# A change to a kernel

A Trainium2 kernel in raw Bass. Each change is traced through the code before it is run; then its result is given, and at the end why.

## The inputs

The reference program's inputs, by name, type and shape:

~~~text
L0_attn_x: float32 [1, 2048, 128]
L0_attn_W_in_o: float32 [128, 512]
L0_attn_b_in_o: float32 [512]
L0_attn_W_out_o: float32 [256, 128]
L0_attn_b_out_o: float32 [128]
L0_attn_W_in_i: float32 [256, 512]
L0_attn_conv_w: float32 [256, 4]
L0_attn_conv_b: float32 [256]
L0_attn_W_xp: float32 [256, 160]
L0_attn_W_dt: float32 [128, 256]
L0_attn_b_dt: float32 [256]
L0_attn_A_log: float32 [256, 16]
L0_attn_D_skip: float32 [256]
L0_attn_W_out_i: float32 [256, 256]
L0_ffn_ln1_w: float32 [128]
L0_ffn_ln1_b: float32 [128]
L0_ffn_q_w: float32 [128, 128]
L0_ffn_q_b: float32 [128]
L0_ffn_k_w: float32 [128, 128]
L0_ffn_k_b: float32 [128]
L0_ffn_v_w: float32 [128, 128]
L0_ffn_v_b: float32 [128]
L0_ffn_o_w: float32 [128, 128]
L0_ffn_o_b: float32 [128]
L0_ffn_ln2_w: float32 [128]
L0_ffn_ln2_b: float32 [128]
L0_ffn_router_w: float32 [128, 16]
L0_ffn_fc1_w: float32 [16, 128, 512]
L0_ffn_fc1_b: float32 [16, 512]
L0_ffn_fc2_w: float32 [16, 512, 128]
L0_ffn_fc2_b: float32 [16, 128]
L1_attn_Wq: float32 [128, 128]
L1_attn_Wk: float32 [128, 128]
L1_attn_Wv: float32 [128, 128]
L1_attn_Wo: float32 [128, 128]
L1_ffn_router_w: float32 [8, 128]
L1_ffn_experts_bias: float32 [8]
L1_ffn_w1: float32 [8, 128, 256]
L1_ffn_w3: float32 [8, 128, 256]
L1_ffn_w2: float32 [8, 256, 128]
L1_ffn_sw1: float32 [1, 128, 256]
L1_ffn_sw3: float32 [1, 128, 256]
L1_ffn_sw2: float32 [1, 256, 128]
~~~

## The kernel

This version passes the check below. Parts that the changes do not touch are left out, as marked.

~~~python
from contextlib import ExitStack
import concourse.bass as bass
from concourse import mybir
ALU = mybir.AluOpType
ACT = mybir.ActivationFunctionType
AX = mybir.AxisListType
F32 = mybir.dt.float32
BF16 = mybir.dt.bfloat16
I32 = mybir.dt.int32
P = 128
T = 2048
D = 128
NT = T // P
CW = 512
NC = T // CW
# ... lines 16 to 20 left out
NEG = -3.0e38
NH = 16
HD = D // NH
SCORE_SCALE = HD ** -0.5
ROWS = 9 * HD
# ... lines 26 to 30 left out
def program(nc, a, out):
    with ExitStack() as ctx:
        ctx.enter_context(nc.allow_non_contiguous_dma(reason="small per-channel vectors"))
        def sb(name, shape, dt=F32):
            return ctx.enter_context(nc.sbuf_tensor(name, shape, dt))
        def sem(name):
            return ctx.enter_context(nc.semaphore(name))
        arena = sb("arena", [P, 18, T])
        extra = sb("extra", [P, 4112])
        psum_a = ctx.enter_context(nc.psum_tensor("psum_a", [P, T], F32))
        psum_b = ctx.enter_context(nc.psum_tensor("psum_b", [P, T], F32))
        psum_ab = [psum_a, psum_b]
        def slot(i):
            return arena[:, i, :]
        def pair(i):
            return arena[:, i:i + 2, :]
        def tiled(ap):
            return ap.rearrange("p (t d) -> p t d", d=D)
        ident = sb("ident", [P, P])
        ident_bf = sb("ident_bf", [P, P], BF16)
        ones_bf = sb("ones_bf", [P, P], BF16)
        tri_bf = sb("tri_bf", [P, P], BF16)
        mask_q = sb("mask_q", [P, 2 * CW], BF16)
# ... lines 54 to 59 stand in the diff
        w_dt = sb("w_dt", [P, DI])
        w_out_i = sb("w_out_i", [P, NM, DI])
        w_turned = sb("w_turned", [P, 2 * DI])
        w_xz = sb("w_xz", [P, 2 * DI])
        b_xz = sb("b_xz", [P, 2 * NM])
        w_delta = sb("w_delta", [P, NM, DI])
        w_out_o = sb("w_out_o", [P, NM, D])
        vec = sb("vec", [P, 64])
# ... lines 68 to 71 left out
        a_neg = sb("a_neg", [P, NM, NS])
        rows = sb("rows", [P, 5, D])
        b_out_row, v_b_row, o_b_row, ln2_w, ln2_b = (rows[:, i, :] for i in range(5))
        w_att = [sb(f"w_att{i}", [P, 4, D]) for i in range(2)]
        w_raw = sb("w_raw", [P, 4, D])
        stats = sb("stats", [P, NT, 6])
        meanvar = sb("meanvar", [P, NT, 2])
        spread = sb("spread", [P, NT])
        scale_of, shift_of = sb("scale_of", [P, 2, NT]), sb("shift_of", [P, 2, NT])
        ln1_b_wide = sb("ln1_b_wide", [P, P])
        att_bias = sb("att_bias", [P, 2 + D])
        carry = sb("carry", [P, NM, NS])
# ... lines 84 to 86 left out
        consts_zeroed = sem("consts_zeroed")
        consts_ready = sem("consts_ready")
# ... lines 89 to 92 left out
        def dve_link(e, ins):
            counts["dve"] += 1
            ins.then_inc(dve_step, 1)
            e.wait_ge(dve_step, counts["dve"])
# ... lines 97 to 105 left out
        xn, xT = slot(1), slot(2)
# ... lines 107 to 162 left out
        x1_ready, out_ready = sem("x1_ready"), sem("out_ready")
        ln1_b_widened, w_scaled = sem("ln1_b_widened"), sem("w_scaled")
        def mamba_loads(e):
            x_rows = a["L0_attn_x"].rearrange("b (t p) d -> p (b t) d", p=P)
            e.dma_start(tiled(x_tok)[:, 0:4, :], x_rows[:, 0:4, :]).then_inc(x_loaded[0], 16)
            early = [
# ... lines 169 to 172 left out
            for dst, src in early:
                e.dma_start(dst, src).then_inc(early_loaded, 16)
            e.dma_start(tiled(x_tok)[:, 4:NT, :], x_rows[:, 4:NT, :]).then_inc(x_loaded[1], 16)
# ... lines 176 to 187 left out
            for dst, src in loads:
                e.dma_start(dst, src).then_inc(mamba_weights_loaded, 16)
# ... lines 190 to 193 left out
        def constants_pool(e):
            e.memset(ident[:, :], 0.0).then_inc(consts_zeroed, 1)
            e.wait_ge(consts_zeroed, 1)
            e.affine_select(out=ident[:, :], in_=ident[:, :], compare_op=ALU.not_equal, fill=1.0, base=0,
                            pattern=[[-1, P]], channel_multiplier=1).then_inc(consts_ready, 1)
            e.memset(xm[:, :, 0:3], 0.0).then_inc(consts_ready, 1)
            for m, v in ((ident_bf[:, :], 0.0), (mask_q[:, :], 0.0), (tri_bf[:, :], 1.0), (mask_k[:, :], 0.0), (select[:, :, :], 0.0),
                         (sum_groups[:, :], 0.0), (ones_bf[:, :], 1.0)):
                e.memset(m, v).then_inc(consts_zeroed, 1)
            e.wait_ge(consts_zeroed, 8)
            e.affine_select(out=ident_bf[:, :], in_=ident_bf[:, :], compare_op=ALU.not_equal, fill=1.0, base=0,
                            pattern=[[-1, P]], channel_multiplier=1).then_inc(consts_ready, 1)
            e.affine_select(out=mask_q[:, 2 * CW - P:], in_=mask_q[:, 2 * CW - P:], compare_op=ALU.is_ge, fill=NEG, base=0,
                            pattern=[[-1, P]], channel_multiplier=1).then_inc(consts_ready, 1)
            e.affine_select(out=tri_bf[:, :], in_=tri_bf[:, :], compare_op=ALU.is_ge, fill=0.0, base=0,
                            pattern=[[1, P]], channel_multiplier=-1).then_inc(consts_ready, 1)
            e.affine_select(out=mask_k[:, :], in_=mask_k[:, :], compare_op=ALU.is_ge, fill=NEG, base=0,
                            pattern=[[1, P]], channel_multiplier=-1).then_inc(consts_ready, 1)
            for g in range(3):
                e.wait_ge(consts_ready, 6 + g)
                e.affine_select(out=select[32 * g:32 * g + 32, :, :], in_=select[32 * g:32 * g + 32, :, :],
                                compare_op=ALU.not_equal, fill=1.0, base=0,
                                pattern=[[-1, 2 * NS], [0, P]], channel_multiplier=1).then_inc(consts_ready, 1)
            for g in range(4):
                e.wait_ge(consts_ready, 9 + g)
# ... lines 219 to 224 stand in the diff
            e.tensor_copy(ln1_b_wide[:, :], ln1_b.to_broadcast([P, P])).then_inc(ln1_b_widened, 1)
            for c in range(NC):
                cols = slice(c * CW, (c + 1) * CW)
                e.wait_ge(piece_freed, PIECE["bc", c] + 1)
# ... lines 229 to 237 left out
            e.tensor_tensor(tiled(x_tok), tiled(x_tok), b_out_row.unsqueeze(1).to_broadcast([P, NT, D]), ALU.add).then_inc(x_scaled, 1)
            e.wait_ge(piece_filled, PIECE["att_bias"] + 1)
            e.tensor_tensor(w_att[0][:, 0:3, :], w_att[0][:, 0:3, :], ln1_w.unsqueeze(2).to_broadcast([P, 3, D]), ALU.mult).then_inc(w_scaled, 1)
# ... lines 241 to 247 left out
        def mamba_sync(e):
            e.wait_ge(piece_freed, PIECE["bc", NC - 1] + 1)
            e.dma_start(c_dram[:, :], arena[NS:2 * NS, 4, :]).then_inc(c_stored, 16)
            e.wait_ge(c_stored, 16)
            e.wait_ge(conv_done, NM * NC)
            for step in range(STEPS):
# ... lines 254 to 256 left out
                e.dma_start(c_rows[step % NCB], c_dram[n:n + 1, h * HALF:(h + 1) * HALF].to_broadcast([P, HALF])).then_inc(c_loaded[step % NCB], 16)
# ... lines 258 to 261 left out
        def mamba_pe(e):
            e.wait_ge(consts_ready, IDENT_READY)
# ... lines 264 to 270 left out
            def turn(n, blocks):
                ps = piece(n)
# ... lines 273 to 275 left out
            for n, what in enumerate(PIECE_ORDER):
# ... lines 277 to 284 left out
                elif kind == "b_xz":
                    ps = piece(n)
# ... lines 287 to 292 left out
                elif kind in ("xm", "z"):
                    e.wait_ge(piece_freed, PIECE["xT", c] + 1)
                    half = 0 if kind == "xm" else DI
                    product(piece(n), [w_xz[:, half + m * P:half + (m + 1) * P]], [xT[:, cols]]).then_inc(piece_filled, 1)
                elif kind == "att_bias":
                    e.wait_ge(attention_weights_loaded, 16 * ATT_LOADS)
                    e.wait_ge(ln1_b_widened, 1)
                    ps = piece(n)
                    for j in range(2):
                        e.matmul(ps[:, j:j + 1], w_att[0][:, j, :], ln1_b, start=True, stop=True)
                    e.matmul(ps[:, 2:2 + D], ln1_b_wide[:, :], w_att[0][:, 2, :], start=True, stop=True).then_inc(piece_filled, 1)
                elif kind == "gate":
                    product(piece(n), [w_in_o[:, DI + m * P:DI + (m + 1) * P]], [xT[:, cols]]).then_inc(piece_filled, 1)
# ... lines 306 to 308 left out
                elif kind == "w_delta":
                    e.wait_ge(piece_freed, PIECE["xp_turn"] + 1)
                    ps = piece(n)
# ... lines 312 to 339 left out
            e.wait_ge(consts_ready, CONSTS)
# ... lines 341 to 347 left out
        def mamba_act(e):
# ... lines 349 to 351 left out
            def read(n, dst, func, bias=None, m=P, width=CW):
                e.wait_ge(piece_filled, n + 1)
                if bias is None:
                    e.activation(dst, bank(n)[0:m, 0:width], func).then_inc(piece_freed, 1)
                else:
                    e.activation(dst, bank(n)[0:m, 0:width], func, bias=bias).then_inc(piece_freed, 1)
# ... lines 358 to 411 left out
            def decay(step, m, dst, done):
                h, n = step // NS, step % NS
                e.wait_ge(delta_ready, 2 * h + 2)
                e.activation(dst, delta[:, m, h * HALF:(h + 1) * HALF], ACT.Exp, scale=a_neg[:, m, n:n + 1]).then_inc(done, 1)
            decay(0, 0, dA0, dA0_ready)
            decay(0, 1, dA1[0], dA1_ready)
            for step in range(STEPS):
# ... lines 419 to 424 left out
                if step < NS:
                    e.wait_ge(scan_done, 2 * step + 2)
                    e.activation(carry[:, :, step:step + 1], hs[step % 2][:, :, HALF - 1:HALF], ACT.Copy).then_inc(carry_saved, 1)
        def mamba_dve(e):
# ... lines 429 to 449 left out
            e.wait_ge(consts_ready, PAD_READY)
# ... lines 451 to 523 left out
        SCORES, DIAGONAL, FULL = [], {}, {}
# ... lines 525 to 541 left out
        ND, NF = 2, 4
        def tail(i):
            return (i % 4 + 1) * P
        def max_piece(*reads):
            at, products, taken = 0, [], []
            for i, c in reads:
                width = CW if c < i // 4 else tail(i)
# ... lines 549 to 552 left out
        MAX_PIECES = [max_piece((1, 0), (5, 1)), max_piece((9, 2), (13, 3))]
# ... lines 554 to 556 left out
        NB = 4
        NMAX = len(MAX_PIECES)
        AHEAD_MAX = 17
        SUM_SLOT, TURN_SLOT = 8, 14
        def step_order(first=False, turns=False, maxima=True, early=True, scores=True):
# ... lines 562 to 565 left out
            order = []
# ... lines 567 to 569 left out
            if maxima:
                queue.insert(min(found + 2, len(queue)), ("maxrow", 0, 1))
            total = sum(vector_time(x) for x in queue)
            done = 0
            for t in range(NSC):
                p = t + LOOK
                if p < NSC or scores:
                    order.append(("scores", p % NSC, p // NSC))
                while queue and done < total * (t + 1) / (NSC if early else 3 * NSC // 5):
                    done += vector_time(queue[0])
                    order.append(queue.pop(0))
                if turns and t == SUM_SLOT:
                    order.append(("sum", 0, 0))
                if turns and t == TURN_SLOT:
                    order.append(("turn", 0, 0))
                for n in range(NS_H):
                    if SET_SLOT[n] == t:
                        order.append(("context", n, 0))
            return order + queue
        def ring_of(order):
            return [x for x in order if x[0] in ("max", "maxrow", "sum", "turn")]
        PAIRS = NH // 2
        ORDERS = {"first": [step_order(), step_order()],
                  "mid": [step_order(turns=True), step_order()],
                  "last": [step_order(turns=True, early=False), step_order(maxima=False, early=False, scores=False)]}
# ... lines 595 to 602 stand in the diff
            return START + {"first": 0, "mid": LEN_RING["first"], "last": LEN_RING["first"]}[kind] + b * len(RINGS[kind][0])
        def first_piece(kind, pair, b):
            at = ring_start(kind, b)
            return at if kind == "first" else at + (pair - 1) * LEN_RING["mid"]
        def phase(kind, b):
            return ring_start(kind, b) % NB
        def summed(pair_after, kind):
            return first_piece(kind, pair_after, 0) + [x[0] for x in RINGS[kind][0]].index("sum") + 1
        LAST_SUM = first_piece("last", PAIRS - 1, 1) + len(RINGS["last"][1])
        masking = sem("masking")
        chunk_scaled = sem("chunk_scaled")
        MAMBA_VARS, MAMBA_CHUNKS = 2, NC
        def prologue_order(L):
            order = [("oi", 0)] if L == 0 else []
            for r in range(NC + 1):
                if L == 0 and r < NC:
                    order.append(("ot", r))
                if L == 0 and r + 1 < NC:
                    order.append(("oi", r + 1))
                if L == 0 and r > 0:
# ... lines 623 to 630 stand in the diff
        def attention(L, x_in, norm, w_cols, wt_raw):
            s = Attention()
            s.filled = sem(f"att{L}_filled")
            s.xT_read = sem(f"att{L}_xT_read")
            s.qkv_read = sem(f"att{L}_qkv_read")
            s.qk_split = sem(f"att{L}_qk_split")
            s.parts_stored = sem(f"att{L}_parts_stored")
            s.ring_filled = sem(f"att{L}_ring_filled")
            s.ring_freed = sem(f"att{L}_ring_freed")
# ... lines 640 to 651 left out
            s.masking = masking
# ... lines 653 to 655 left out
            s.m_loaded = [sem(f"att{L}_m_loaded{b}") for b in range(2)]
            s.e_loaded = [sem(f"att{L}_e_loaded{b}") for b in range(2)]
            s.maxrow_loaded = [sem(f"att{L}_maxrow_loaded{b}") for b in range(2)]
            s.q_dram = nc.dram_tensor(f"q_parts{L}", [NH, 3, HD, T], BF16).ap()
# ... lines 660 to 669 stand in the diff
            s.ctx, s.ctxT = slot(11), slot(3)
            s.ek, s.mq, s.mk, s.eq = (slot(12 + i).bitcast(BF16).rearrange("p (b n) -> p b n", b=2) for i in range(4))
            s.pt_diagonal = [slot(4), slot(5)]
            s.pt_full = [slot(6), slot(7), slot(16), slot(17)]
# ... lines 674 to 677 left out
            s.unread = extra[:, 1024:2048].bitcast(BF16).rearrange("p (b n) -> p b n", b=NB)
            s.mpart = extra[:, 2048:2112].rearrange("p (t c) -> p t c", c=NC)
            s.mneg = extra[:, 2112:2128]
            s.mrest = extra[:, 2128:2144]
            s.mparts = extra[:, 2320:2384].bitcast(BF16)
# ... lines 683 to 685 left out
            s.wt_raw = wt_raw
            s.L = L
            s.norm = norm
            return s
# ... lines 690 to 696 stand in the diff
                if what == "ctx":
                    for t in tiles:
                        i = e.transpose(psum_a[:, t], s.ctx[:, t], ident[:, :])
                elif what == "out":
                    e.wait_ge(s.ctx_read, c + 1)
                    for t in tiles:
                        i = e.matmul(psum_b[:, t], s.ctxT[:, t], s.w[:, 3, :], start=True, stop=True)
                elif what == "rows":
                    e.wait_ge(chunk_normed, MAMBA_CHUNKS + NC * (2 * s.L + 1) + c + 1)
                    for t in tiles:
                        i = e.transpose(psum_a[:, t], rows[:, t], ident[:, :])
                else:
# ... lines 709 to 711 left out
                    logits(c)
                    continue
                i.then_inc(s.filled, 1)
        def tail_act(e, s, x, rows, rowsT, rows_read, affine_ready, after_second=None):
            for c in range(NC):
                e.wait_ge(s.filled, tail_at(s, "ctx", c))
                e.activation(s.ctxT[:, c * CW:(c + 1) * CW], psum_a[:, c * CW:(c + 1) * CW], ACT.Copy).then_inc(s.ctx_read, 1)
            def scaled(c):
                at = NC * (2 * s.L + 1) + c + 1
                e.wait_ge(chunk_var, MAMBA_VARS + at)
                e.activation(scale_of[:, 0, 4 * c:4 * c + 4], scale_of[:, 0, 4 * c:4 * c + 4], ACT.Sqrt).then_inc(chunk_std, 1)
                e.wait_ge(chunk_scaled, at)
# ... lines 724 to 727 left out
            def turned(c):
                e.wait_ge(s.filled, tail_at(s, "rows", c))
                e.activation(rowsT[:, c * CW:(c + 1) * CW], psum_a[:, c * CW:(c + 1) * CW], ACT.Copy).then_inc(rows_read, 1)
# ... lines 731 to 738 left out
        def tail_dve(e, s, x, residual, rows, added, affine_ready):
            def affine(c):
                chunk = tiled(rows)[:, 4 * c:4 * c + 4, :]
                e.wait_ge(affine_ready, c + 1)
                dve_link(e, e.tensor_tensor(chunk, chunk, ln2_w.unsqueeze(1).to_broadcast([P, 4, D]), ALU.mult))
                e.tensor_tensor(chunk, chunk, ln2_b.unsqueeze(1).to_broadcast([P, 4, D]), ALU.add).then_inc(chunk_normed, 1)
            for c in range(NC):
                cols, tiles = slice(c * CW, (c + 1) * CW), slice(4 * c, 4 * c + 4)
                at = NC * (2 * s.L + 1) + c + 1
                e.wait_ge(s.filled, tail_at(s, "out", c))
                e.tensor_tensor(x[:, cols], psum_b[:, cols], residual[:, cols], ALU.add).then_inc(added, 1)
# ... lines 750 to 757 left out
                e.wait_ge(chunk_std, MAMBA_VARS + at)
                dve_link(e, e.reciprocal(scale_of[:, 0, tiles], scale_of[:, 0, tiles]))
                e.scalar_tensor_tensor(shift_of[:, 0, tiles], meanvar[:, tiles, 0], -1.0, scale_of[:, 0, tiles], ALU.mult, ALU.mult).then_inc(chunk_scaled, 1)
                if affine_ready is not None and c:
                    affine(c - 1)
            if affine_ready is not None:
# ... lines 764 to 769 stand in the diff
        def probabilities(s, b, kind, quad, k, width):
            pt = s.pt_diagonal[quad % ND] if kind == "diagonal" else s.pt_full[(2 * b + quad) % NF]
            return pt[:, (k + 1) * CW - width:(k + 1) * CW]
        DIAGONAL_PARTS = [(0, 0, 192, CW), (1, 1, 192, CW), (2, 2, 256, CW), (3, 3, 384, CW), (3, 0, 0, 192), (2, 1, 128, 192)]
# ... lines 774 to 779 left out
        def ones_column(b):
            return b * (HD + 1) + HD
        def att_sync(e, s):
            for c in range(NC):
                cols = slice(c * CW, (c + 1) * CW)
                e.wait_ge(s.qk_split, c + 1)
                for i in range(3):
                    e.dma_start(s.q_dram[:, i, :, cols], s.parts[:, 0, i, cols]).then_inc(s.parts_stored, 16)
                for i in range(5):
                    e.dma_start(s.k_dram[:, i, :, cols], s.parts[:, 1, i % 3, cols]).then_inc(s.parts_stored, 16)
            e.wait_ge(s.parts_stored, 8 * NC * 16)
            e.wait_ge(s.pool_set, 1)
            def load(q, k, h, b, done):
                for r in range(3):
                    e.dma_start(q[24 * r:24 * r + 24, b, :],
                                s.q_dram[bass.ds(h, 1), :, :, :].rearrange("a i d t -> (a i d) t")).then_inc(done, 16)
                    e.dma_start(k[24 * r:24 * r + 24, b, :],
                                s.k_dram[bass.ds(h, 1), r:r + 3, :, :].rearrange("a i d t -> (a i d) t")).then_inc(done, 16)
            def maxrow(h, b):
# ... lines 799 to 801 left out
                e.dma_start(s.eq[ROWS:ROWS + 3, b, :], s.m_dram[b, :, :].rearrange("(i t) p -> i (t p)", i=3)).then_inc(s.maxrow_loaded[b], 16)
            def step(h, b, load_max=True):
                e.wait_ge(s.context_done, NS_H * (h + 1))
                load(s.eq, s.ek, h + 1, 1 - b, s.e_loaded[1 - b])
# ... lines 806 to 813 stand in the diff
            with e.Fori(0, NH // 2 - 2) as i:
                step(2 * i, 0)
                step(2 * i + 1, 1)
            for h in range(NH - 4, NH - 1):
                step(h, h % 2, load_max=h + 3 < NH)
        def att_pool(e, s):
            e.wait_ge(s.filled, s.at["oi", NC - 1] if s.L == 0 else s.at["xT", 0])
            e.memset(s.ek[64:ROWS + 3, :, :], 1.0).then_inc(s.pool_set, 1)
# ... lines 822 to 826 left out
            e.wait_ge(s.v_read, NC)
            def stage(h, b):
                e.tensor_copy(s.vs[:, b, :, ones_column(b) - HD:ones_column(b)], tiled(s.v)[:, :, bass.ds(h * HD, HD)]).then_inc(s.value_staged, 1)
            e.wait_ge(s.qk_split, NC)
            e.memset(arena[:, 4:6, :], 0.0).then_inc(s.pool_set, 1)
            stage(0, 0)
            stage(1, 1)
            if s.L == 0:
                e.wait_ge(h_scaled, 1)
                e.tensor_tensor(tiled(hidden), tiled(hidden), wide(o_b_row), ALU.add).then_inc(h_biased, 1)
# ... lines 837 to 860 left out
        def att_pe(e, s):
            if s.L == 1:
                e.wait_ge(y_exp_ready, E0)
# ... lines 864 to 869 stand in the diff
                if what == "oi":
                    e.wait_ge(yg_ready, 1 + c // 2)
                    if c:
                        e.wait_ge(out_ready, c)
                    else:
                        e.wait_ge(dBu_done, STEPS)
# ... lines 876 to 885 stand in the diff
                elif what == "xT":
                    e.wait_ge(chunk_normed, MAMBA_CHUNKS + NC * 2 * s.L + c + 1)
                    if c:
                        e.wait_ge(s.xT_read, c)
                    for t in tiles:
                        i = e.transpose(psum_a[:, 3 * CW + t.start:3 * CW + t.stop], s.xn[:, c * CW + t.start:c * CW + t.stop], ident[:, :])
# ... lines 892 to 899 stand in the diff
                    e.wait_ge(s.xT_read, c + 1)
                    if c:
                        e.wait_ge(s.qkv_read, c)
                    elif s.L == 0:
                        e.wait_ge(w_scaled, 1)
                    else:
                        e.wait_ge(s.weights_read, 1)
                    i = e.matmul(psum_b[:, n * CW:(n + 1) * CW], s.w[:, n, :], s.xT[:, cols], start=True, stop=True)
# ... lines 908 to 913 stand in the diff
                e.wait_ge(s.ring_freed, at - NB + 1)
            def ring_piece(h, b, n, x):
                ps, kind, k = ring(n), x[0], x[1]
                if kind == "max":
                    for i, c, width, at in MAX_PIECES[k][0]:
                        m = e.matmul(ps[:, at:at + width], s.mq[0:ROWS, b, i * P:(i + 1) * P], s.mk[0:ROWS, b, c * CW:c * CW + width],
                                     start=True, stop=True)
                else:
                    e.wait_ge(s.maxrow_split, h + 1)
                    m = e.transpose(ps[:, 0:64].bitcast(BF16), s.mparts[:, :], ident_bf[:, :])
                m.then_inc(s.ring_filled, 1)
            def scores(h, b, p):
                c, blocks, kind, quad = SCORES[p]
                e.wait_ge(s.exp_done, NSC * h + p + 1)
                for j, k, width, at in blocks:
                    m = e.matmul(score_bank(p)[:, at:at + width], s.ek[0:ROWS + 3, b, j * P:(j + 1) * P],
                                 s.eq[0:ROWS + 3, b, (c + 1) * CW - width:(c + 1) * CW], start=True, stop=(kind == "full"))
                    if kind == "diagonal":
                        m = e.matmul(score_bank(p)[:, at:at + P], ident_bf[:, :], mask_k[:, :], start=False, stop=True)
# ... lines 933 to 955 left out
            def turn(n, sum_number):
                e.wait_ge(s.ring_freed, sum_number)
# ... lines 958 to 960 left out
            def step(kind, pair, b):
                h, idx = 2 * pair + b, 0
                for what, k, ahead in ORDERS[kind][b]:
                    if what == "scores":
# ... lines 965 to 968 left out
                    elif what == "context":
                        if k == 0:
                            e.wait_ge(s.value_staged, h + 1)
# ... lines 972 to 978 stand in the diff
                        elif what == "turn":
                            turn(phase(kind, b) + idx, summed(pair, kind))
# ... lines 981 to 987 stand in the diff
                ring_wait(AHEAD + n)
                ring_piece(ahead - 1, ahead - 1, AHEAD + n, (kind, k))
            e.wait_ge(s.e_loaded[0], 96)
# ... lines 991 to 1004 left out
            e.wait_ge(s.ring_freed, LAST_SUM + 2)
        def att_act(e, s):
            if s.wt_raw is not None:
                e.wait_ge(s.weights_turned, 1)
                e.activation(s.w[:, :, :].rearrange("p a n -> p (a n)"), psum_b[:, 0:4 * P], ACT.Copy).then_inc(s.weights_read, 1)
            def normalize(c):
                rows = 2 - s.L
                tiles = slice(4 * c, 4 * c + 4)
                e.wait_ge(chunk_var, MAMBA_VARS + NC * 2 * s.L + c + 1)
                e.activation(scale_of[:, 0:rows, tiles], scale_of[:, 0:rows, tiles], ACT.Sqrt).then_inc(chunk_std, 1)
# ... lines 1015 to 1019 left out
            def turned(c):
                e.wait_ge(s.filled, s.at["xT", c])
                e.activation(s.xT[:, c * CW:(c + 1) * CW], psum_a[:, 3 * CW:4 * CW], ACT.Copy).then_inc(s.xT_read, 1)
            def queries_keys(c):
                cols = slice(c * CW, (c + 1) * CW)
                if c >= 2:
                    e.wait_ge(s.qk_split, c - 1)
                for n, (what, scale, bias) in enumerate((("q", SCORE_SCALE, q_b_scaled), ("k", 1.0, k_b))):
                    e.wait_ge(s.filled, s.at[what, c])
                    for dst in (s.full[:, c % 2, n, :], s.parts[:, n, 0, cols]):
                        if s.L == 0:
                            i = e.activation(dst, psum_b[:, n * CW:(n + 1) * CW], ACT.Identity, scale=scale, bias=bias)
# ... lines 1032 to 1037 stand in the diff
                        normalize(r)
                    if r > 0:
# ... lines 1040 to 1045 stand in the diff
                i.then_inc(h_scaled, 1)
            else:
                for c in range(NC):
                    normalize(c)
# ... lines 1050 to 1056 stand in the diff
            e.wait_ge(s.pool_set, 5)
            e.sem_inc(s.context_read, 1)
            def read_context(kind, pair, b, c):
                e.wait_ge(s.context_done, sets_done(2 * pair + b, CHUNK_SET[c]))
                if kind != "first":
                    e.wait_ge(s.add_done, NC * (pair - 1) + c + 1)
                e.activation(s.oe[b][:, c, :], context_bank, ACT.Copy).then_inc(s.context_read, 1)
            def exp_piece(h, b, p):
                c, blocks, kind, quad = SCORES[p]
                e.wait_ge(s.scores_filled, NSC * h + p + 1)
                if blocks[0][1] == 0:
                    before, per = (quad - ND, NC) if kind == "diagonal" else (quad - NF, NC * (NC - 1) // 2)
                    e.wait_ge(s.context_done, sets_done(h if before >= 0 else h - 1, SET_OF[kind, before % per]))
                for j, k, width, at in blocks:
                    m = e.activation(probabilities(s, b, kind, quad, k, width), score_bank(p)[:, at:at + width], ACT.Exp)
# ... lines 1072 to 1090 left out
        def att_dve(e, s):
            def gated_out(c):
                e.wait_ge(s.filled, s.at["oi", c])
                e.tensor_tensor(out_i[:, c % 2, :, :], psum_a[:, 0:2 * CW].rearrange("p (m n) -> p m n", m=NM),
                                arena[:, 5:7, c * CW:(c + 1) * CW], ALU.mult).then_inc(out_ready, 1)
            def statistics(c):
                cols = slice(c * CW, (c + 1) * CW)
                if s.L == 0:
                    if c == 0:
                        e.wait_ge(x_scaled, 1)
                    e.wait_ge(s.filled, s.at["ot", c])
                    e.tensor_tensor(x1[:, cols], psum_a[:, 2 * CW:3 * CW], x_tok[:, cols], ALU.add).then_inc(x1_ready, 1)
                    e.wait_ge(x1_ready, c + 1)
                else:
                    e.wait_ge(gathered[c], 16 * 2 * 4)
                    for k in range(2):
                        for t in range(4 * c, 4 * c + 4):
                            i = e.scalar_tensor_tensor(x2[:, t * D:(t + 1) * D], got[k][:, t * D:(t + 1) * D], gates[:, t, k:k + 1],
                                                       x2[:, t * D:(t + 1) * D], ALU.mult, ALU.add)
                        dve_link(e, i)
                tiles = slice(4 * c, 4 * c + 4)
                for t in range(4 * c, 4 * c + 4):
                    i = e.bn_stats(stats[:, t, :], s.x[:, t * D:(t + 1) * D])
                dve_link(e, i)
                for t in range(4 * c, 4 * c + 4):
                    i = e.bn_aggr(meanvar[:, t, :], stats[:, t, :])
                dve_link(e, i)
                if s.L == 0:
                    e.tensor_scalar(scale_of[:, 1, tiles], meanvar[:, tiles, 1], EPS, None, ALU.add)
                    i = e.tensor_scalar(scale_of[:, 0, tiles], meanvar[:, tiles, 1], 1.0 + EPS, EPS * EPS, ALU.mult, ALU.add)
                else:
                    i = e.tensor_scalar(scale_of[:, 0, tiles], meanvar[:, tiles, 1], EPS, None, ALU.add)
                i.then_inc(chunk_var, 1)
            def scales(c):
                tiles = slice(4 * c, 4 * c + 4)
                e.wait_ge(chunk_std, MAMBA_VARS + NC * 2 * s.L + c + 1)
                dve_link(e, e.reciprocal(scale_of[:, 0:2 - s.L, tiles], scale_of[:, 0:2 - s.L, tiles]))
                for j in range(2 - s.L):
                    i = e.scalar_tensor_tensor(shift_of[:, j, tiles], meanvar[:, tiles, 0], -1.0, scale_of[:, j, tiles], ALU.mult, ALU.mult)
                i.then_inc(chunk_scaled, 1)
            def split(c):
                cols = slice(c * CW, (c + 1) * CW)
                e.wait_ge(s.qkv_read, c + 1)
                if c:
                    e.wait_ge(s.qk_split, c)
                dve_link(e, e.tensor_tensor(s.rest, s.full[:, c % 2, :, :], s.parts[:, :, 0, cols], ALU.subtract))
                dve_link(e, e.tensor_copy(s.parts[:, :, 1, cols], s.rest))
# ... lines 1138 to 1145 stand in the diff
                    if r < NC:
                        statistics(r)
                        scales(r)
                    if r + 1 < NC:
                        gated_out(r + 1)
# ... lines 1151 to 1163 stand in the diff
                e.wait_ge(s.split_step, 4 * h + k + 1)
            def ring_read(pair, b, n, number, x):
# ... lines 1166 to 1181 stand in the diff
                        link(h, 1, e.tensor_copy(s.mparts[:, 0:16], s.mneg))
                        link(h, 2, e.tensor_tensor(s.mrest, s.mneg, s.mparts[:, 0:16], ALU.subtract))
                        link(h, 3, e.tensor_copy(s.mparts[:, 16:32], s.mrest))
                        e.tensor_tensor(s.mparts[:, 32:48], s.mrest, s.mparts[:, 16:32], ALU.subtract).then_inc(s.maxrow_split, 1)
                else:
                    e.tensor_copy(s.mrow[:, (b + 1) % 2, :], ps[0:48, 0:64].bitcast(BF16)).then_inc(s.maxrow_turned, 1)
                    e.wait_ge(s.maxrow_turned, h + 1)
                    e.sem_inc(s.ring_freed, 1)
            def sum_read(n, number):
                e.wait_ge(s.ring_filled, number + 1)
                e.tensor_copy(s.sum_turned, ring(n)[:, 0:CW]).then_inc(s.ring_freed, 1)
            def turn_read(pair, n, number):
                e.wait_ge(s.ring_filled, number + 1)
                got = ring(n)[:, 0:CW].rearrange("p (t c k) -> p c t k", t=4, c=NC)
                e.reciprocal(s.recip, got[:, :, :, 0:2 * (HD + 1)].rearrange("p c t (g j) -> p c t g j", g=2)[:, :, :, :, HD]).then_inc(s.recip_ready, 1)
                e.wait_ge(s.recip_ready, pair + 1)
                for g in range(2):
                    m = e.tensor_tensor(s.ctx.rearrange("p (c t d) -> p c t d", c=NC, d=D)[:, :, :, bass.ds(2 * pair * HD + g * HD, HD)],
                                        got[:, :, :, g * (HD + 1):g * (HD + 1) + HD],
                                        s.recip[:, :, :, g].unsqueeze(3).to_broadcast([P, NC, 4, HD]), ALU.mult)
                m.then_inc(s.ring_freed, 1)
            def step(kind, pair, b):
                for idx, x in enumerate(RINGS[kind][b]):
# ... lines 1205 to 1228 left out
        def attention_loads(e):
# ... lines 1230 to 1233 left out
            for dst, src in ((q_b, "q_b"), (k_b, "k_b"), (ln1_w, "ln1_w"), (ln1_b, "ln1_b")):
                e.dma_start(dst, a[f"L0_ffn_{src}"].rearrange("(p a) -> p a", a=1)).then_inc(attention_weights_loaded, 16)
            for dst, src in ((v_b_row, "v_b"), (o_b_row, "o_b"), (ln2_w, "ln2_w"), (ln2_b, "ln2_b")):
                e.dma_start(dst, row_of(a[f"L0_ffn_{src}"])).then_inc(attention_weights_loaded, 16)
# ... lines 1238 to 1275 left out
        logits, expert_ids, spare, spare2, probs = (by_expert(cut(256 * i, 256)) for i in range(5))
        picks = cut(1280, 512).rearrange("p (t s e) -> p t s e", s=2, e=E0)
        picks_bf = cut(1792, 256).bitcast(BF16)
        place = cut(2048, 512).rearrange("p (t s e) -> p t s e", s=2, e=E0)
        before = cut(2560, 512).rearrange("p (t s e) -> p t s e", s=2, e=E0)
        largest, second, index, total, = (cut(3072 + 16 * i, 16) for i in range(4))
# ... lines 1282 to 1353 left out
        def moe0_pe(e):
            def logits(c):
# ... lines 1356 to 1365 left out
            e.matmul(psum_a[:, CW:2 * CW], ones_bf[:, :], picks_bf, start=True, stop=True).then_inc(places_filled, 1)
# ... lines 1367 to 1403 left out
        def moe0_act(e):
            tail_act(e, att0, hidden2, xt, xtT, xtT_read, xt_scaled)
            e.wait_ge(logits_filled, 1)
            e.activation(fc1_b, psum_b[:, CW:CW + E0 * KF], ACT.Copy).then_inc(fc1_b_read, 1)
# ... lines 1408 to 1419 left out
        def moe0_dve(e):
# ... lines 1421 to 1431 left out
            e.tensor_tensor(probs, logits, wide_e(largest), ALU.subtract).then_inc(shifted_ready, 1)
# ... lines 1433 to 1474 left out
            def outputs(x):
# ... lines 1476 to 1479 left out
                e.tensor_tensor(y_exp[:, b, :, :], psum_ab[b][:, 3 * CW:3 * CW + CAP].rearrange("p (s d) -> p s d", d=D),
                                fc2_b[:, x:x + 1, :].to_broadcast([P, ST, D]), ALU.add).then_inc(y_exp_ready, 1)
# ... lines 1482 to 1535 left out
        def moe1_pe(e):
            def logits(c):
                if c == 0:
                    e.wait_ge(moe1_loaded, 32)
                    e.transpose(psum_b[:, CW:CW + E1], router1_raw, ident[0:E1, 0:E1]).then_inc(router1_turned, 1)
# ... lines 1541 to 1547 left out
            def gate_up(c, b, u, first):
                ps = psum_ab[c % 2]
# ... lines 1550 to 1594 left out
        def moe1_act(e):
            def router1():
                e.wait_ge(router1_turned, 1)
                e.activation(router1_w, psum_b[:, CW:CW + E1], ACT.Copy).then_inc(router1_read, 1)
# ... lines 1599 to 1658 left out
        def _(e):
# ... lines 1660 to 1667 left out
            for c in range(NC):
                e.wait_ge(unit_added, UNITS - NC + c + 1)
                e.dma_start(out.rearrange("b (t p) d -> p (b t) d", p=P)[:, 4 * c:4 * c + 4, :],
                            tiled(x3)[:, 4 * c:4 * c + 4, :]).then_inc(out_stored, 16)
# ... lines 1672 to 1674 left out
        def _(e):
            constants_pool(e)
            e.wait_ge(consts_ready, CONSTS)
# ... lines 1678 to 1684 left out
        def _(e):
# ... lines 1686 to 1691 left out
        def _(e):
# ... lines 1693 to 1698 left out
        def _(e):
# ... lines 1700 to 1730 left out
~~~

## The check

Each version is built for the chip and then run in the instruction-level simulator with its race detector on. The run must end, and the outputs must be finite and agree with the reference within bounds. A version can fail by a data race, a semaphore race, a deadlock, NaN or inf, wrong values, a read of memory that it has not written, or a refusal by the build. The simulator fills memory that was never written with NaN and refuses most reads of bytes that still belong to an earlier tile. The race detector takes semaphore waits and drains, with what follows from them, as order. Queue order serves between TensorE's matmuls and transposes, except in the row-tile case below; on another engine it does not order a compute instruction's write after an earlier compute instruction's read, whatever the distance. It also counts as data races, when nothing orders them, two engines on one PSUM bank and 32-partition quadrant, reads included; two matmuls from different row tiles of one tiling mode into one bank and quadrant; and two Pool instructions in which different Q7 cores both read or both write the same 16 partitions, the cores being counted from each operand's start partition. A wait on an engine's compute instruction covers its earlier compute instructions. Most reads of SBUF or PSUM bytes last written under another tensor's name are refused, padding included.

## Change 1, to the kernel above

~~~diff
--- before.py
+++ after.py
@@ -54,6 +54,7 @@
         mask_k = sb("mask_k", [P, P], BF16)
         select = sb("select", [96, 2 * NS, P], BF16)
         sum_groups = sb("sum_groups", [P, 32])
+        spread_rows = sb("spread_rows", [HD, 2, 3, 9 * HD], BF16)
         w_in_o = sb("w_in_o", [P, 2 * DI])
         w_in_i = sb("w_in_i", [P, NM, 2 * DI])
         w_xp = sb("w_xp", [P, NM, P + 2 * NS])
@@ -219,6 +220,14 @@
                 e.affine_select(out=sum_groups[32 * g:32 * g + 32, :], in_=sum_groups[32 * g:32 * g + 32, :],
                                 compare_op=ALU.not_equal, fill=1.0, base=0,
                                 pattern=[[-1, 32]], channel_multiplier=1).then_inc(consts_ready, 1)
+            e.memset(spread_rows[:, :, :, :], 0.0).then_inc(consts_zeroed, 1)
+            e.wait_ge(consts_zeroed, 9)
+            blocks = spread_rows[:, :, :, :].rearrange("p w i (r j d) -> p w i r j d", r=3, d=HD)
+            for w in range(2):
+                for i in range(3):
+                    e.tensor_copy(blocks[:, 0, i, i, :, :] if w == 0 else blocks[:, 1, i, :, i, :],
+                                  ident_bf[0:HD, 0:HD].unsqueeze(1).to_broadcast([HD, 3, HD])).then_inc(consts_ready, 1)
+        SPREADS = 19
         IDENT_READY, PAD_READY, CONSTS = 1, 2, 13
         def mamba_pool(e):
             e.wait_ge(attention_weights_loaded, 16 * ATT_LOADS)
@@ -595,8 +604,23 @@
         RINGS = {kind: [ring_of(order) for order in orders] for kind, orders in ORDERS.items()}
         LEN_RING = {kind: sum(len(ring) for ring in rings) for kind, rings in RINGS.items()}
         assert LEN_RING["mid"] % NB == 0
-        FIRST_RING = ([("max", n, 1) for n in range(NMAX)] + [("max", n, 2) for n in range(2)] + [("maxrow", 0, 1)]
+        def chunk_needed(n):
+            return max(i // 4 for i, _, _, _ in MAX_PIECES[n][0])
+        BY_CHUNK = [[n for n in range(NMAX) if chunk_needed(n) == c] for c in range(NC)]
+        def early_work(c):
+            rows_of = [[("rows", w, r) for w in range(2)] for r in range(NC)]
+            pieces = [("max", n, c) for n in BY_CHUNK[c]]
+            return rows_of[c] + (pieces if c < NC - 2 else pieces[:4] + rows_of[NC - 1] + pieces[4:])
+        EARLY_PARTS = [early_work(c) for c in range(NC - 1)]
+        EARLY = [x for part in EARLY_PARTS for x in part]
+        FIRST_RING = ([("max", n, 1) for n in BY_CHUNK[NC - 1]] + [("max", n, 2) for n in range(2)] + [("maxrow", 0, 1)]
                       + [("max", n, 2) for n in range(2, AHEAD_MAX)])
+        assert FIRST_RING[len(BY_CHUNK[NC - 1]) - 1] == ("max", NMAX - 1, 1)
+        early_filled, early_freed, rows_made = sem("early_filled"), sem("early_freed"), sem("rows_made")
+        def early_count(L, kind, at):
+            return sum(x[0] == kind for x in L * EARLY + EARLY[:at])
+        def early_at(L, x):
+            return L * len(EARLY) + EARLY.index(x) + 1
         AHEAD = NB
         START = AHEAD + len(FIRST_RING)
         def ring_start(kind, b):
@@ -623,8 +647,12 @@
                     order += [("q", r - 1), ("k", r - 1), ("v", r - 1)]
                 if r < NC:
                     order.append(("xT", r))
+                if L == 0 and r >= 2:
+                    order.append(("early", r - 2))
                 if L == 1 and r < NC:
                     order += [("q", r), ("k", r), ("v", r)]
+                    if r > 0:
+                        order.append(("early", r - 1))
             return order
         class Attention:
             pass
@@ -660,10 +688,11 @@
             s.k_dram = nc.dram_tensor(f"k_parts{L}", [NH, 5, HD, T], BF16).ap()
             s.m_dram = nc.dram_tensor(f"max_rows{L}", [2, 3 * QT, P], BF16).ap()
             s.order = prologue_order(L)
-            s.at = {x: n + 1 for n, x in enumerate(s.order)}
+            s.steps = [x for x in s.order if x[0] != "early"]
+            s.at = {x: n + 1 for n, x in enumerate(s.steps)}
             s.v_read = sem(f"att{L}_v_read")
             s.x, s.xn, s.xT = slot(1), x_in, slot(3)
-            s.parts = arena[:, 14:18, :].rearrange("p a n -> p (a n)").bitcast(BF16).rearrange("p (w i n) -> p w i n", w=2, i=4)
+            s.parts = arena[:, 15:18, :].rearrange("p a n -> p (a n)").bitcast(BF16).rearrange("p (w i n) -> p w i n", w=2, i=3)
             s.full = slot(4).rearrange("p (b w n) -> p b w n", b=2, w=2)
             s.rest = slot(7)[:, 0:2 * CW].rearrange("p (w n) -> p w n", w=2)
             s.v = slot(10)
@@ -690,7 +719,7 @@
         TAIL = [("ctx", 0), ("ctx", 1), ("out", 0), ("ctx", 2), ("out", 1), ("ctx", 3), ("out", 2), ("out", 3), ("rows", 0), ("rows", 1),
                 ("logits", 0), ("rows", 2), ("logits", 1), ("rows", 3), ("logits", 2), ("logits", 3)]
         def tail_at(s, what, c):
-            return len(s.order) + [x for x in TAIL if x[0] != "logits"].index((what, c)) + 1
+            return len(s.steps) + [x for x in TAIL if x[0] != "logits"].index((what, c)) + 1
         def tail_pe(e, s, rows, rows_read, added, logits):
             for what, c in TAIL:
                 tiles = [slice(t * P, (t + 1) * P) for t in range(4 * c, 4 * c + 4)]
@@ -764,6 +793,8 @@
                 affine(NC - 1)
         def ring(n):
             return psum_b[:, n % NB * CW:(n % NB + 1) * CW]
+        def early_bank(at):
+            return psum_b[:, (2 + at % 2) * CW:(3 + at % 2) * CW]
         context_bank = psum_a[:, 3 * CW:4 * CW]
         def score_bank(p):
             return psum_a[:, (p % LOOK) * CW:(p % LOOK + 1) * CW]
@@ -806,8 +837,8 @@
                 maxrow(h + 1, 1 - b)
                 if load_max:
                     load(s.mq, s.mk, h + 3, 1 - b, s.m_loaded[1 - b])
-            load(s.mq, s.mk, 0, 0, s.m_loaded[0])
             load(s.mq, s.mk, 1, 1, s.m_loaded[1])
+            e.wait_ge(rows_made, early_count(s.L, "rows", len(EARLY)))
             load(s.eq, s.ek, 0, 0, s.e_loaded[0])
             maxrow(0, 0)
             load(s.mq, s.mk, 2, 0, s.m_loaded[0])
@@ -864,6 +895,25 @@
                 for i in range(4):
                     t = e.transpose(psum_b[:, i * P:(i + 1) * P], s.wt_raw[:, i, :], ident[:, :])
                 t.then_inc(s.weights_turned, 1)
+            def early_piece(x):
+                kind, k, c = x
+                at = EARLY.index(x)
+                if at >= 2:
+                    before = EARLY[at - 2][0]
+                    e.wait_ge(rows_made if before == "rows" else early_freed, early_count(s.L, before, at - 1))
+                if kind == "rows":
+                    e.wait_ge(s.qk_split, c + 1)
+                    e.wait_ge(consts_ready, SPREADS)
+                    for i in range(3):
+                        m = e.matmul(early_bank(at)[0:ROWS, :], spread_rows[0:HD, k, i, :], s.parts[0:HD, k, i, c * CW:(c + 1) * CW],
+                                     start=(i == 0), stop=(i == 2))
+                    m.then_inc(early_filled, 1)
+                else:
+                    e.wait_ge(rows_made, s.L * 2 * NC + 2 * (c + 1))
+                    for i, c, width, place in MAX_PIECES[k][0]:
+                        m = e.matmul(early_bank(at)[:, place:place + width], s.mq[0:ROWS, 0, i * P:(i + 1) * P],
+                                     s.mk[0:ROWS, 0, c * CW:c * CW + width], start=True, stop=True)
+                    m.then_inc(early_filled, 1)
             for what, c in s.order:
                 cols = slice(c * CW, (c + 1) * CW)
                 tiles = [slice(t * P, (t + 1) * P) for t in range(4)]
@@ -876,10 +926,16 @@
                     for m in range(NM):
                         i = accumulate(e, psum_a[:, m * CW:(m + 1) * CW], [w_out_i[:, k, m * P:(m + 1) * P] for k in range(NM)],
                                        [gate_in[:, k, cols] for k in range(NM)])
+                elif what == "early":
+                    for x in EARLY_PARTS[c]:
+                        early_piece(x)
+                    continue
                 elif what == "ot":
                     e.wait_ge(out_ready, c + 1)
                     if c:
                         e.wait_ge(x1_ready, c)
+                    if c >= 2:
+                        e.wait_ge(s.v_read, c - 1)
                     for t in tiles:
                         i = accumulate(e, psum_a[:, 2 * CW + t.start:2 * CW + t.stop], [out_i[:, c % 2, k, t] for k in range(NM)],
                                        [w_out_o[:, k, :] for k in range(NM)])
@@ -892,8 +948,10 @@
                 elif what == "v":
                     if c:
                         e.wait_ge(s.v_read, c)
+                    if s.L == 0:
+                        e.wait_ge(x1_ready, min(c + 2, NC))
                     for t in tiles:
-                        i = e.matmul(psum_b[:, 2 * CW + t.start:2 * CW + t.stop], s.xT[:, c * CW + t.start:c * CW + t.stop], s.w[:, 2, :],
+                        i = e.matmul(psum_a[:, 2 * CW + t.start:2 * CW + t.stop], s.xT[:, c * CW + t.start:c * CW + t.stop], s.w[:, 2, :],
                                      start=True, stop=True)
                 else:
                     n = ("q", "k").index(what)
@@ -908,6 +966,8 @@
                 i.then_inc(s.filled, 1)
             e.wait_ge(s.qkv_read, NC)
             e.wait_ge(s.v_read, NC)
+            e.wait_ge(rows_made, early_count(s.L, "rows", len(EARLY)))
+            e.wait_ge(early_freed, early_count(s.L, "max", len(EARLY)))
             e.sem_inc(s.ring_filled, AHEAD)
             e.sem_inc(s.context_done, NS_H)
             def ring_wait(at):
@@ -972,7 +1032,7 @@
                         context(h, b, k)
                     else:
                         if what == "max" and ahead == 2 and k == 0:
-                            e.wait_ge(s.m_loaded[b], 96 * (pair + 2))
+                            e.wait_ge(s.m_loaded[b], 96 * (pair + 1 + b))
                         ring_wait(first_piece(kind, pair, b) + idx)
                         if what == "sum":
                             sum_pair(pair - 1, phase(kind, b) + idx)
@@ -981,7 +1041,6 @@
                         else:
                             ring_piece(h + ahead, (b + ahead) % 2, phase(kind, b) + idx, (what, k))
                         idx += 1
-            e.wait_ge(s.m_loaded[0], 96)
             for n, (kind, k, ahead) in enumerate(FIRST_RING):
                 if (kind, k, ahead) == ("max", 0, 2):
                     e.wait_ge(s.m_loaded[1], 96)
@@ -1032,6 +1091,11 @@
                         else:
                             i = e.activation(dst, psum_b[:, n * CW:(n + 1) * CW], ACT.Copy, scale=scale)
                 i.then_inc(s.qkv_read, 1)
+            def first_rows(c):
+                for w, dst in enumerate((s.mq, s.mk)):
+                    e.wait_ge(early_filled, early_at(s.L, ("rows", w, c)))
+                    e.activation(dst[0:ROWS, 0, c * CW:(c + 1) * CW], early_bank(EARLY.index(("rows", w, c)))[0:ROWS, :],
+                                 ACT.Copy).then_inc(rows_made, 1)
             if s.L == 0:
                 for r in range(NC + 1):
                     if r < NC:
@@ -1040,6 +1104,9 @@
                         queries_keys(r - 1)
                     if r < NC:
                         turned(r)
+                    if r >= 2:
+                        first_rows(r - 2)
+                first_rows(NC - 1)
                 for t in range(NT):
                     i = e.activation(hidden[:, t * D:(t + 1) * D], x1[:, t * D:(t + 1) * D], ACT.Identity,
                                      scale=scale_of[:, 1, t:t + 1], bias=shift_of[:, 1, t:t + 1])
@@ -1050,7 +1117,10 @@
                     turned(c)
                     queries_keys(c)
                     e.wait_ge(s.filled, s.at["v", c])
-                    e.activation(s.v[:, c * CW:(c + 1) * CW], psum_b[:, 2 * CW:3 * CW], ACT.Copy).then_inc(s.v_read, 1)
+                    e.activation(s.v[:, c * CW:(c + 1) * CW], psum_a[:, 2 * CW:3 * CW], ACT.Copy).then_inc(s.v_read, 1)
+                    if c > 0:
+                        first_rows(c - 1)
+                first_rows(NC - 1)
             e.wait_ge(s.qkv_read, NC)
             e.wait_ge(s.v_read, NC)
             e.sem_inc(s.exp_done, LOOK)
@@ -1138,8 +1208,27 @@
                 e.tensor_tensor(s.parts[:, :, 2, cols], s.rest, s.parts[:, :, 1, cols], ALU.subtract).then_inc(s.qk_split, 1)
             def values(c):
                 e.wait_ge(s.filled, s.at["v", c])
-                e.tensor_tensor(tiled(s.v)[:, 4 * c:4 * c + 4, :], tiled(psum_b[:, :])[:, 8:12, :],
+                e.tensor_tensor(tiled(s.v)[:, 4 * c:4 * c + 4, :], tiled(psum_a[:, :])[:, 8:12, :],
                                 v_b_row.unsqueeze(1).to_broadcast([P, 4, D]), ALU.add).then_inc(s.v_read, 1)
+            def max_read(k, ps, unread, freed):
+                if MAX_PIECES[k][1][0][4]:
+                    e.sem_inc(s.masking, 1)
+                for i, c, at, length, masked in MAX_PIECES[k][1]:
+                    if masked:
+                        e.wait_ge(consts_ready, CONSTS)
+                        m = e.tensor_tensor_reduce(unread[:, at:at + length], ps[:, at:at + length], mask_q[:, 2 * CW - length:], 1.0, NEG,
+                                                   ALU.add, ALU.max, s.mpart[:, i, c:c + 1])
+                    else:
+                        m = e.tensor_reduce(s.mpart[:, i, c:c + 1], ps[:, at:at + length], AX.X, ALU.max)
+                m.then_inc(freed, 1)
+            def early(part):
+                for x in EARLY_PARTS[part]:
+                    if x[0] == "max":
+                        at = EARLY.index(x)
+                        e.wait_ge(early_filled, early_at(s.L, x))
+                        max_read(x[1], early_bank(at), s.unread[:, at % NB, :], early_freed)
+            dve_link(e, e.memset(s.mpart, NEG))
+            dve_link(e, e.memset(s.mparts, 0.0))
             if s.L == 0:
                 gated_out(0)
                 for r in range(NC + 1):
@@ -1151,13 +1240,18 @@
                     if r > 0:
                         split(r - 1)
                         values(r - 1)
+                    if r >= 2:
+                        early(r - 2)
             else:
+                statistics(0)
+                scales(0)
                 for c in range(NC):
-                    statistics(c)
-                    scales(c)
+                    if c + 1 < NC:
+                        statistics(c + 1)
+                        scales(c + 1)
                     split(c)
-            dve_link(e, e.memset(s.mpart, NEG))
-            dve_link(e, e.memset(s.mparts, 0.0))
+                    if c:
+                        early(c - 1)
             e.sem_inc(s.ring_freed, AHEAD)
             def link(h, k, ins):
                 ins.then_inc(s.split_step, 1)
@@ -1166,16 +1260,7 @@
                 h, ps = 2 * pair + b + x[2], ring(n)
                 e.wait_ge(s.ring_filled, number + 1)
                 if x[0] == "max":
-                    if MAX_PIECES[x[1]][1][0][4]:
-                        e.sem_inc(s.masking, 1)
-                    for i, c, at, length, masked in MAX_PIECES[x[1]][1]:
-                        if masked:
-                            e.wait_ge(consts_ready, CONSTS)
-                            m = e.tensor_tensor_reduce(s.unread[:, n % NB, at:at + length], ps[:, at:at + length], mask_q[:, 2 * CW - length:], 1.0, NEG,
-                                                       ALU.add, ALU.max, s.mpart[:, i, c:c + 1])
-                        else:
-                            m = e.tensor_reduce(s.mpart[:, i, c:c + 1], ps[:, at:at + length], AX.X, ALU.max)
-                    m.then_inc(s.ring_freed, 1)
+                    max_read(x[1], ps, s.unread[:, n % NB, :], s.ring_freed)
                     if x[1] == NMAX - 1:
                         e.wait_ge(s.ring_freed, number + 1)
                         link(h, 0, e.tensor_reduce(s.mneg, s.mpart, AX.X, ALU.max, negate=True))
~~~

### Trace

1. Hunks in order.
- `spread_rows` `[8,2,3,72]` BF16 added, 864 bytes per partition.
- Pool: one memset (`consts_zeroed`), six copies (`consts_ready`), `SPREADS = 19`.
- Lists `BY_CHUNK`, `EARLY_PARTS`, `FIRST_RING`; semaphores `early_filled`, `early_freed`, `rows_made`.
- `prologue_order` gains `early`; `s.steps` drives `s.at` and `tail_at`; `s.parts` moves to slots 15-17.
- `early_bank`: `psum_b` banks 2 and 3.
- Sync: the head 0 load of `mq`/`mk` goes, a `rows_made` wait comes.
- PE: `early_piece`, v moves to `psum_a` bank 2, new waits, `m_loaded` counts change.
- ACT: `first_rows`. DVE: `max_read`, `early`, memsets moved up, L=1 loop skewed.

2. Constants. `consts_zeroed` reaches 1+7=8 and the new memset makes 9, the value waited for. `consts_ready` was 13 and six copies make 19. The copies read `ident_bf[0:8,0:8]`, whose affine_select is third; the last `wait_ge(consts_ready, 9 + g)` asks 12. The Trainium skill's GPSIMD page warns that consecutive Pool instructions are no barrier; both sources here have completion waits. All operands start at partition 0, so cores match. For w=0 the copy fills `r=i`, all j; for w=1 `j=i`, all r. The six outputs are disjoint where they share a matrix, each `[8,3,8]`.

3. Does the spread give the same scores? Query row (r,j,d) is part r, key row (r,j,d) is part j, so the 72-row product sums all nine part products. The DMA layout gave query part j with key part (r+j)%3: the same nine. Head 0 is partitions 0:8 of `s.parts`, by the `[NH,HD]` order in `q_dram`. Each output is one bf16 value times 1 plus zeros, so the copy back to bf16 is exact. The matmul is K=8, M=72, N=512: one bank, both operands bf16 at partition 0.

4. `s.parts` size: 3*2048 fp32 = 12288 bf16 = 2*3*2048. `mq` is slot 13, `mk` slot 14, `eq` slot 15. `first_rows` writes 13 and 14, so it misses `parts`. `eq` overlaps parts (0,0) and (0,1): Sync loads `eq` after `parts_stored` at 8*NC*16 and `rows_made` at 8 (L=0) or 16, past the last spread matmul. `pt_full` covers 16 and 17; ACT writes it after its own `early_filled` waits, and scores need the loads that follow `parts_stored`.

5. Does slot 13 still hold something at L=0? Pool's wait on `("oi", NC-1)` before its memset in slot 12 hints at a late reader nearby. Order: r=0 ot0, oi1, xT0; r=1 ot1, oi2, q0,k0,v0, xT1; r=2 ot2, oi3, q1,k1,v1, xT2, early 0. The rows matmul follows oi3 on PE, and matmuls complete in program order, so ACT's wait on `early_filled` covers any oi reader. Other tenants of slots 13, 15, 17 are in lines left out.

6. `psum_a` bank 2 now carries ot and v at L=0. v0 waits `x1_ready` 2: ot0 and ot1 read. ot2 waits `v_read` 1, so v0 is read. v2 waits 4, v3 waits min(5,4)=4. ot3 waits `v_read` 2. DVE performs statistics(r) before values(r-1), so each wait can be met. At L=1 only v uses it, gated by `v_read` c. Scores take the bank after PE's `v_read` NC wait.

7. Early banks. At index 0 and 1, banks 2 and 3 are free of v. Index `at` waits for `at-2`: `early_count(..., at - 1)` counts that entry inclusively, in `rows_made` or `early_freed` by its kind. So each PE write follows the ACT or DVE read of that bank. Each of the three semaphores has one incrementing engine. At L=1 the 8 rows of the first layer offset the count (`s.L * 2 * NC`).

8. Ring join. PE waits for all rows and maxima, then for `qkv_read`, before ring pieces reuse banks 0-3. First piece is number 4, needing `ring_freed` 1, met by DVE's `sem_inc` of 4. `unread[at % 4]` is rewritten four indices later; the chain through PE's `at-2` waits covers it, rows entries included. Entry to the ring is covered by the `early_freed` total. `mpart` is cleared with `dve_link` before the first early maximum, and the reduction at piece NMAX-1 waits `ring_freed`, after all of them; the assert fixes that piece last for chunk 3.

9. `m_loaded`. Bank 0 now first loads head 2, so step pair 0, b=0 needs 96 = 96*(0+1+0). For b=1, heads 1 and 3 are loaded: 96*2. Middle, pair 3, b=0: heads 2,4,6,8 give 96*4. Does `load(s.mq, s.mk, 2, 0)` overwrite head 0 too soon? It follows `maxrow(0, 0)`, whose wait is left out, but the later head loads stand in the same place after a maxrow.

10. Deadlock at L=0. PE early 0 (r=2) needs `qk_split` 1, made at r=1. ACT reaches `first_rows(0)` after turned(2), which PE issued earlier. Early 1 (r=3) needs `qk_split` 2 from r=2. Last: early 2 runs rows 2, four maxima, rows 3 (`qk_split` 4), rest; DVE does split(3), values(3), early(2), and ACT does first_rows(2), first_rows(3). No cycle. Filled counts skip `early` through `continue`, matching `s.steps`.

11. Deadlock at L=1. PE: xT c, q, k, v, early c-1. DVE iteration c: statistics and scales c+1, split c, early c-1. scales(c+1) needs ACT normalize(c+1), which follows first_rows(c-1), which needs split(c-1), from the previous DVE iteration, and old maxima freed by early(c-2), also previous. At c=3 no scales remain; rows 3 needs four maxima freed by early(2), which follows split(3). It drains.

12. The moved memsets of `s.mpart` and `s.mparts` (extra 2048-2112, 2320-2384) now precede every wait in `att_dve`, and `unread` (1024-2048) is written between statistics at L=1. At L=0 `extra` may hold mamba data and at L=1 the router's `cut` regions may lie there (`place` at 2048). Their owners and last readers are in lines left out; the printed routing work is DVE's own and far earlier. No printed line shows a live reader.

13. Space: arena 147456 plus extra 16448, and the printed smaller tensors near 40 KB, leave room for 864 bytes unless unseen tensors are large; growth is small and the total cannot be formed.

14. Weighing. No fault follows from printed lines. The riskiest access is `first_rows` writing slots 13 and 14 while the prologue still runs, closed at L=0 by `e.wait_ge(early_filled, early_at(...))` behind oi3 on PE. What is left is a possible race on unseen tenants of `extra` or slots 13-17. The forecast is that the version passes, with a data race as the chief alternative.

Verdict before the run: it passes the check (chance of passing: 72 in 100).

### Result

The version passed the check. It also gave the right result on a Trainium2 chip.

## Why change 1 passed

A near version failed with a data race:

~~~text
RaceCondition: Single-core race (core 0)
WRITE(arena) without proper synchronization with prior op READ(arena) which is PE instruction #388, but this WRITE is only synchronized with PE instructions through #383. The current op is SDMA packets on HWDGE queue of SP (qSPDynamicHW) engines 0,1,2,3,4,5,6,7,8,9,10,11 (#107 on engine 0).
Prior Instruction I-7846 :  PE Matmult wait:S[consts_ready]>=19 out=[dt.float32@psum_b_set+1536:[[2048, 72], [1, 512]]] in=[dt.bfloat16@arena_set+62464:[[73728, 8], [1, 512]], dt.bfloat16@spread_rows_set:[[432, 8], [1, 72]]] start_tensor_calc=True stop_tensor_calc=False tile_size=(32, 128) tile_position=(0, 0) 
[cut]
~~~

From that version to this one:

~~~diff
--- before.py
+++ after.py
@@ -839,4 +839,5 @@
                     load(s.mq, s.mk, h + 3, 1 - b, s.m_loaded[1 - b])
             load(s.mq, s.mk, 1, 1, s.m_loaded[1])
+            e.wait_ge(rows_made, early_count(s.L, "rows", len(EARLY)))
             load(s.eq, s.ek, 0, 0, s.e_loaded[0])
             maxrow(0, 0)
~~~

`s.eq` is `slot(15)`. `s.parts` now begins at slot 15, so `load(s.eq, s.ek, 0, 0, s.e_loaded[0])` writes part 0 of the queries. The old kernel read `parts` through the DMAs that `parts_stored` counts. The change adds a PE reader in `early_piece`, which `parts_stored` does not cover.

The line that keeps it right is `e.wait_ge(rows_made, early_count(s.L, "rows", len(EARLY)))` on Sync, before the load. ACT increments `rows_made` only after `early_filled`, which PE posts on the last matmul of each rows piece. The counts are 8 in the first layer and 16 in the second.

The near version differs only by lacking that wait. Its message names a PE read at `arena_set+62464`: slot 15 starts at bf16 element 61440, so this is chunk 2 (1024 = 2*512) of query part 0. The output at `psum_b` +1536 is bank 3, and the wait is `consts_ready>=19`. The writer is a DMA on SP over 12 engines, which fits 24 partitions, so it is likely the `q` half of this load. SP was ordered only through PE #383, while the reader is #388.

That a DMA write must be ordered after an earlier PE read of the same bytes is the race detector's rule, seen in the message.

The trace in hindsight. Step 4 decided it: it finds the overlap of `eq` with `parts` and closes it with `rows_made` at 8 or 16. Step 14 names another access, slots 13 and 14, as the riskiest.

Step 8 is false in "PE waits for all rows and maxima, then for `qkv_read`": the code waits for `qkv_read` and `v_read` first, then `rows_made` and `early_freed`. Step 12 is false in "the printed routing work is DVE's own": `picks_bf` is read by a PE matmul in `moe0_pe`.

Steps 5, 9, 12 and 13 rested on left-out lines: tenants of the slots, the wait in `maxrow`, the owners of `extra`, and the space total. The pass settles these for the check; the chip run gave the right result.

To carry over. When a change adds a reader on another engine to a buffer that a later DMA load overwrites, check that the load's waits cover the new reader too, and not only the stores that read the buffer before.
